# A change to a kernel

A Trainium2 kernel in raw Bass. Each change is traced through the code before it is run; then its result is given, and at the end why.

## The inputs

From the reference program:

~~~python
kernel_name = 'mk_macaron_d1_jaxref_r4_e3b5d6'
~~~

The reference program's inputs, by name, type and shape:

~~~text
L0_attn_x: float32 [2, 1024, 512]
L0_attn_Wq: float32 [512, 512]
L0_attn_Wk: float32 [512, 512]
L0_attn_Wv: float32 [512, 256]
L0_attn_Wgk1: float32 [512, 16]
L0_attn_Wgk2: float32 [16, 512]
L0_attn_bgk2: float32 [512]
L0_attn_Wg: float32 [512, 256]
L0_attn_Wnorm: float32 [64]
L0_attn_Wo: float32 [256, 512]
L0_ffn_gate_w: float32 [64, 512]
L0_ffn_mask_up_w: float32 [8, 512, 8]
L0_ffn_gate_proj_w: float32 [8, 352, 512]
L0_ffn_up_proj_w: float32 [8, 352, 512]
L0_ffn_down_proj_w: float32 [8, 512, 352]
L0_ffn_inv_map: int32 [8, 8]
~~~

## The kernel

This version passes the check below. Parts that the changes do not touch are left out, as marked.

~~~python
from contextlib import ExitStack
import numpy as np
import concourse.bass as bass
from concourse import mybir
ALU = mybir.AluOpType
ACT = mybir.ActivationFunctionType
AX = mybir.AxisListType
F32 = mybir.dt.float32
F32R = mybir.dt.float32r
I32 = mybir.dt.int32
P = 128
TOK = 2048
D = 512
KC = D // P
NB = 512
BLOCKS = TOK // NB
NT = NB // P
E = 64
HE = E // 2
G = 8
GS = E // G
I = 352
HALF = G * I // 2 // P
CH = 2 * HALF
TOPK = 8
H = 4
DV = 64
LOW = 16
CK = 64
NCK = NB // CK
EPS = 1e-5
SCALE = float(P) ** -0.5
NORM = 1.0 / 16.0
GW = 2 * P * KC
W_LO, W_M, WW = GW, 2 * GW, 2 * GW + 2 * P
SLABS = 7
S_V, S_G, S_QK, S_WO = 0, 1, 2, 6
PHASES = 8
BLK = (0, 1, 2, 0, 3, 1, 2, 3)
FINAL = (False, False, False, True, False, True, True, True)
ATT = {1: 0, 2: 1, 4: 2, 5: 3}
LN_R = (0, 1, 3, 5, 6, 8, 10, 11)
LN_T = (2, 4, 7, 9)
SLOTS = 3 * CH
def phase_a(b):
    return BLK.index(b)
def att_phase(t):
    return (1, 2, 4, 5)[t]
def build(nc, x, wgu, wdn, wat, w_gate, w_mup, w_gk1, w_gk2, bgk, wnorm, inv, c_id, c_mask, c_reset, c_iota, out):
    with ExitStack() as ctx:
        def sb(name, shape, dt=F32):
            return ctx.enter_context(nc.sbuf_tensor(name, shape, dt))
        def sem(name):
            return ctx.enter_context(nc.semaphore(name))
        scr_w = nc.dram_tensor("scr_w", (CH, P, WW), F32, kind="Internal").ap()
        scr_d = nc.dram_tensor("scr_d", (CH, P, 2 * D), F32, kind="Internal").ap()
        scr_s = nc.dram_tensor("scr_s", (2, G, NB), F32, kind="Internal").ap()
        scr_t = nc.dram_tensor("scr_t", (SLABS, P, 2 * GW), F32, kind="Internal").ap()
# ... lines 59 to 62 left out
        x_hi = sb("x_hi", [P, 2, KC, NB], F32R)
        x_lo = sb("x_lo", [P, 2, KC, NB], F32R)
# ... lines 65 to 72 left out
        gate_s = sb("gate_s", [P, KC, 2 * E], F32R)
        k1_s = sb("k1_s", [P, KC, P], F32R)
        gk2_s = sb("gk2_s", [P, D], F32R)
        zs = sb("zs", [P, NB], F32R)
        og = sb("og", [P, 2, 2, 2, P], F32R)
        bias = sb("bias", [P, H])
        wn = sb("wn", [P, DV])
        ident = sb("ident", [P, P])
        reset = sb("reset", [P, NB])
        perm = sb("perm", [E, E])
        perm_i = sb("perm_i", [E, E], I32)
        perm_w = sb("perm_w", [E, E])
        iota = sb("iota", [E, 1])
        stats = sb("stats", [P, NT, 6])
        mv = sb("mv", [P, NT, 2])
# ... lines 88 to 118 left out
        raw_k2 = k2t[:].rearrange("p a b -> p (a b)")
        xn = o_all[:].rearrange("p (a b) c -> p a (b c)", a=2)
        tb_flat = tb[:].rearrange("p a b -> p (a b)")
        r_a, r_b, r_c = (tb_flat[:, i * NT * E:(i + 1) * NT * E].rearrange("p (t e) -> p t e", t=NT) for i in range(3))
        route = tb_flat[:, 3 * NT * E:3 * NT * E + NT * 2 * P].rearrange("p (t c) -> p t c", t=NT)
        w_eT = tb_flat[0:E, 3 * NT * E + NT * 2 * P:3 * NT * E + NT * 2 * P + NB]
        e_pos, e_neg, e_rest = tb[:, 0:2, :], tb[:, 2:4, :], tb[:, 4:6, :]
        zmin, spl = tb[:, 0:4, :], b_all
        bank = [ctx.enter_context(nc.psum_tensor(f"bank{i}", [P, NB], F32)) for i in range(8)]
        YB, GB, UB, W0, W1 = bank[0:4], bank[4], bank[5], bank[6], bank[7]
        ld_id, ld_gate, ld_mup, ld_perm, ld_const, ld_mask = (
            sem(n) for n in ("ld_id", "ld_gate", "ld_mup", "ld_perm", "ld_const", "ld_mask"))
        ld_x = [sem(f"ld_x{i}") for i in range(5)]
        ld_x0 = [sem(f"ld_x0_{i}") for i in range(NT)]
        gate_hi_ok, gate_ok, decay_hi, decay_ok = (sem(n) for n in ("gate_hi_ok", "gate_ok", "decay_hi", "decay_ok"))
        raw_gu_in = [sem(f"raw_gu_in{i}") for i in range(2)]
        raw_d_in = [sem(f"raw_d_in{i}") for i in range(2)]
        raw_t_in = sem("raw_t_in")
        w_in = [sem(f"w_in{i}") for i in range(2)]
        d_in = [sem(f"d_in{i}") for i in range(2)]
        t_in = [sem(f"t_in{i}") for i in range(2)]
        st_w = [sem(f"st_w{i}") for i in range(2)]
# ... lines 141 to 147 left out
        pool_init, setup_hi, setup_lo, perm_ok = (sem(n) for n in ("pool_init", "setup_hi", "setup_lo", "perm_ok"))
        zero_ok = sem("zero_ok")
        g_ok, u_ok, d_used, sig_ok, t1_ok, t2_ok, a_hi_ok, a_lo_ok, x_ok = (
            sem(n) for n in ("g_ok", "u_ok", "d_used", "sig_ok", "t1_ok", "t2_ok", "a_hi_ok", "a_lo_ok", "x_ok"))
        stats_ok, mv_ok, ve_ok, rstd_ok, xn_ok, xT_ok, x_hi_ok, x_lo_ok = (
            sem(n) for n in ("stats_ok", "mv_ok", "ve_ok", "rstd_ok", "xn_ok", "xT_ok", "x_hi_ok", "x_lo_ok"))
        logit_ok, logit_cp, rmax_ok, exp_ok, top_ok, wT_ok, wT_cp, flat_ok, gmax_ok, gexp_ok, route_ok, routeT_ok, route_cp = (
            sem(n) for n in ("logit_ok", "logit_cp", "rmax_ok", "exp_ok", "top_ok", "wT_ok", "wT_cp", "flat_ok", "gmax_ok",
                             "gexp_ok", "route_ok", "routeT_ok", "route_cp"))
        dve_step = sem("dve_step")
        v_mm, g_mm, vt_ok, gt_ok, gtw_ok, z1_ok, zs_hi_ok, zs_ok, z_mm, zmin_ok, zabs_ok, zexp_ok, zln_ok = (
            sem(n) for n in ("v_mm", "g_mm", "vt_ok", "gt_ok", "gtw_ok", "z1_ok", "zs_hi_ok", "zs_ok", "z_mm", "zmin_ok",
                             "zabs_ok", "zexp_ok", "zln_ok"))
        scan_ok, rest_ok, e_ok, q_mm, k_mm, q_cp, k_cp, qe_ok, kd_ok, k2_ok = (
            sem(n) for n in ("scan_ok", "rest_ok", "e_ok", "q_mm", "k_mm", "q_cp", "k_cp", "qe_ok", "kd_ok", "k2_ok"))
        k2T_ok, k2_cp, sc_ok, sc_cp, sc_mask, upd_ok, state_ok, o_ok, o_cp, ms_ok, rr_ok, og_ok = (
            sem(n) for n in ("k2T_ok", "k2_cp", "sc_ok", "sc_cp", "sc_mask", "upd_ok", "state_ok", "o_ok", "o_cp", "ms_ok",
                             "rr_ok", "og_ok"))
        ogT_ok, og_hi_ok, og_lo_ok, wo_ok, x2_ok = (sem(n) for n in ("ogT_ok", "og_hi_ok", "og_lo_ok", "wo_ok", "x2_ok"))
        x_t = x.rearrange("(b t p) d -> b p t d", p=P, t=NT)
        out_t = out.rearrange("(b t p) d -> b p t d", p=P, t=NT)
        N_CONST = 10
        def wait(eng, s, v):
            if v > 0:
                eng.wait_ge(s, v)
        def cols(i, n=P):
            return slice(i * n, (i + 1) * n)
        def xr(b):
            return x_res[:, b % 3, :, :]
        def tr_bank(p, i):
            return YB[i] if p == 0 else W1
        def router_src(p):
            return q_all[:] if p == phase_a(3) else xr(BLK[p])
        def group_rows(c):
            j, half = c // 2, c % 2
            ends = [r for r in range(32, P, 32) if (j * P + r) % I == 0]
            return [(half * (G // 2) + (j * P + r0) // I, r0, r1) for r0, r1 in zip([0] + ends, ends + [P])]
        def s_fill(n):
            return 16 * sum(len(group_rows(i % CH)) for i in range(n % 2, n + 1, 2))
        def slab_at(t, s):
            n = t * SLABS + s
            return n % 2, n // 2 + 1
        block = ctx.enter_context(nc.Block())
        @block.sync
        def _(sp):
            def raw(c):
# ... lines 194 to 198 left out
            def raw_slab(s):
                wait(sp, t_lo_ok, s)
                sp.dma_start(raw_t, wat[s]).then_inc(raw_t_in, 16)
# ... lines 202 to 207 left out
            def load_d(p, c):
                n, half = p * CH + c, c % 2
                if p == 1 and c < 2:
                    sp.wait_ge(st_d[half], 16 * HALF)
                sp.wait_ge(d_used, n - 1)
                sp.dma_start(dt[:, half, :].bitcast(F32), scr_d[c]).then_inc(d_in[half], 16)
            for i in range(NT):
# ... lines 215 to 258 left out
            def store_d(c):
                pool.wait_ge(d_lo_ok, c + 1)
                pool.dma_start(scr_d[c], dt[:, c % 2, :].bitcast(F32)).then_inc(st_d[c % 2], 16)
            def store_t(s):
                pool.wait_ge(t_lo_ok, s + 1)
                pool.dma_start(scr_t[s], tw[:, s % 2, :].bitcast(F32)).then_inc(st_t[s % 2], 16)
            def load_t(t, s):
                slot, fill = slab_at(t, s)
                pool.dma_start(tw[:, slot, :].bitcast(F32), scr_t[s]).then_inc(t_in[slot], 16)
# ... lines 268 to 300 left out
            def rms(t, h):
                pool.wait_ge(ms_ok, t * H + h + 1)
                nc.gpsimd.tensor_tensor(rr[:], ms[:], mhalf[:], ALU.pow).then_inc(rr_ok, 1)
            def store_out(p):
                for i in range(NT):
                    pool.wait_ge(x_ok, p * NT + i + 1)
                    pool.dma_start(out_t[BLK[p]][:, i, :], xr(BLK[p])[:, i, :]).then_inc(st_out[i], 16)
# ... lines 308 to 333 left out
        def _(act):
            def copy(dst, src):
                return nc.scalar.activation(dst, src, ACT.Copy)
            def gu_hi(c):
                half = c % 2
                act.wait_ge(raw_gu_in[half], 16 * (c // 2 + 1))
                wait(act, u_ok, c - 1)
                wait(act, st_w[half], 16 * (c // 2))
                copy(wt[:, half, 0:GW], raw_gu[:, half, :]).then_inc(gu_hi_ok, 1)
            def d_hi(c):
                half = c % 2
                act.wait_ge(raw_d_in[half], 16 * (c // 2 + 1))
                wait(act, d_used, c - 1)
                wait(act, st_d[half], 16 * (c // 2))
                copy(dt[:, half, 0:D], raw_d[:, half, :]).then_inc(d_hi_ok, 1)
            def t_hi(s):
                act.wait_ge(raw_t_in, 16 * (s + 1))
                wait(act, st_t[s % 2], 16 * (s // 2))
                copy(tw[:, s % 2, 0:GW], raw_t).then_inc(t_hi_ok, 1)
            def m_top(c):
                act.wait_ge(m_raw_ok, c + 1)
                wait(act, u_ok, c - 1)
                wait(act, st_w[c % 2], 16 * (c // 2))
                copy(wt[:, c % 2, W_M:WW], m_raw).then_inc(m_top_ok, 1)
            def hi(r, i, s, b):
                act.wait_ge(xT_ok, r * NT + i + 1)
                copy(x_hi[:, s, :, cols(i)], b[:].rearrange("p (k c) -> p k c", k=KC)).then_inc(x_hi_ok, 1)
            def router(p, k):
                r = LN_R[p]
                if k in (32, 33, 35, 36):
                    i = (32, 33, 35, 36).index(k)
                    if i == 0 and p:
                        wait(act, u_ok, (p - 1) * CH)
                        if p - 1 in ATT:
                            act.wait_ge(k_mm, (ATT[p - 1] + 1) * H)
                    hi(r, i, p % 2, tr_bank(p, i))
                elif k == 38:
                    act.wait_ge(logit_ok, p + 1)
                    if p - 1 in ATT:
                        act.wait_ge(k2_ok, 2 * ATT[p - 1] + 2)
                    copy(r_a, W1[:].rearrange("p (t c) -> p t c", t=NT)[:, :, 0:E]).then_inc(logit_cp, 1)
                elif k == 39:
                    act.wait_ge(rmax_ok, p + 1)
                    nc.scalar.activation(r_b, r_b, ACT.Exp).then_inc(exp_ok, 1)
                elif k == 43:
                    act.wait_ge(wT_ok, p + 1)
                    copy(w_eT, W1[0:E, :]).then_inc(wT_cp, 1)
                elif k == 45:
                    act.wait_ge(gmax_ok, p + 1)
                    nc.scalar.activation(r_b, r_b, ACT.Exp).then_inc(gexp_ok, 1)
                elif k in (49, 50, 51):
                    i = k - 49
                    act.wait_ge(routeT_ok, p * 3 + i + 1)
                    if i == 0:
                        wait(act, u_ok, (p - 1) * CH)
                    b = YB[i + 1] if p == 0 else W1
                    if i < 2:
                        copy(softT[:, p % 2, i, :], b[:]).then_inc(route_cp, 1)
                    else:
                        wait(act, st_s, 16 * p)
                        copy(scal_row[:], b[0:G, :]).then_inc(route_cp, 1)
                        act.wait_ge(route_cp, 3 * (p + 1))
                        act.dma_start(scr_s[p % 2], scal_row[:]).then_inc(st_s, 16)
            def exps(t, pair):
                hs = slice(2 * pair, 2 * pair + 2)
                act.wait_ge(scan_ok, t * H + 2 * pair + 2)
                act.wait_ge(rest_ok, 2 * t + pair + 1)
                act.wait_ge(scan_ok, (t + 1) * H)
                wait(act, k2_ok, 2 * t + pair)
                nc.scalar.activation(e_pos, b_all[:, hs, :], ACT.Exp, scale=NORM).then_inc(e_ok, 1)
                nc.scalar.activation(e_neg, b_all[:, hs, :], ACT.Exp, scale=-NORM).then_inc(e_ok, 1)
                nc.scalar.activation(e_rest, e_rest, ACT.Exp, scale=NORM).then_inc(e_ok, 1)
            def attention(t, k, q):
# ... lines 407 to 412 left out
                elif k == 14:
                    act.wait_ge(z1_ok, t + 1)
                    wait(act, z_mm, t * H)
                    copy(zs[:], W1[:]).then_inc(zs_hi_ok, 1)
                elif k in (16, 17, 18, 19):
                    h = k - 16
                    act.wait_ge(z_mm, t * H + h + 1)
                    act.wait_ge(zmin_ok, t * H + h + 1)
                    if h == 0:
                        wait(act, sc_ok, t * H)
                    nc.scalar.activation(spl[:, h, :], (W1, W0)[h % 2][:], ACT.Abs, bias=bias[:, h:h + 1]).then_inc(zabs_ok, 1)
                    if h == H - 1:
                        act.wait_ge(zabs_ok, (t + 1) * H)
# ... lines 426 to 435 left out
                elif 22 <= k <= 29:
                    h = (k - 22) // 2
                    if k % 2 == 0:
                        act.wait_ge(q_mm, t * H + h + 1)
                        wait(act, o_ok, t * H)
                        copy(q_all[:, h, :], W1[:]).then_inc(q_cp, 1)
                    else:
                        act.wait_ge(k_mm, t * H + h + 1)
                        wait(act, k2T_ok, t * H)
                        copy(k_all[:, h, :], W0[:]).then_inc(k_cp, 1)
                    if k in (25, 29):
                        exps(t, k // 28)
                if k >= 30 and (k - 30) // 6 < H:
                    h = (k - 30) // 6
                    if (k - 30) % 6 == 0:
                        act.wait_ge(k2T_ok, t * H + h + 1)
                        wait(act, upd_ok, t * H + h)
                        copy(k2t[:], W0[:].rearrange("p (t c) -> p t c", t=NT)).then_inc(k2_cp, 1)
                    elif (k - 30) % 6 == 1:
                        act.wait_ge(sc_ok, t * H + h + 1)
                        wait(act, o_ok, t * H + h - 1)
                        if t == 0 and h == 0:
                            act.wait_ge(zero_ok, 3)
                        b = W0[:].rearrange("p (t c) -> p t c", t=NT)
                        copy(scm[0:CK, h % 2, :, 0:CK], b[0:CK, :, 0:CK])
                        copy(scm[CK:P, h % 2, :, CK:P], b[CK:P, :, CK:P]).then_inc(sc_cp, 1)
                if k in (40, 46, 52, 58):
                    h = (k - 40) // 6
# ... lines 464 to 467 left out
                    copy(o_all[0:CK, :, cols(h, DV)], b[0:CK, :, 0:DV])
                    copy(o_all[CK:P, :, cols(h, DV)], b[CK:P, :, DV:2 * DV]).then_inc(o_cp, 1)
                elif k in (61, 62, 63, 64):
                    i = k - 61
                    act.wait_ge(ogT_ok, t * NT + i + 1)
                    wait(act, wo_ok, t * NT + i - 1)
                    copy(og[:, i % 2, 0, :, :], W1[:, 0:2 * P].rearrange("p (v c) -> p v c", v=2)).then_inc(og_hi_ok, 1)
            def pieces(n):
                q, k = n // SLOTS, n % SLOTS
                if q in ATT:
                    attention(ATT[q], k, q)
                if q + 1 < PHASES:
                    router(q + 1, k)
            def load_s(n):
                p, c = n // CH, n % CH
                if c < 2:
                    act.wait_ge(st_s, 16 * (p + 1))
                for g, r0, r1 in group_rows(c):
                    act.dma_start(s_bc[r0:r1, n % 2, :], scr_s[p % 2, g, :].partition_broadcast(r1 - r0)).then_inc(s_in[n % 2], 16)
            def silu(n):
                act.wait_ge(g_ok, n + 1)
                wait(act, t1_ok, n)
                nc.scalar.activation(sig[:], GB[:], ACT.Silu).then_inc(sig_ok, 1)
            def round_a(n):
                act.wait_ge(t2_ok, n + 1)
                wait(act, d_used, n - 1)
                copy(a_hi[:, n % 2, :], act_t[:]).then_inc(a_hi_ok, 1)
            def decay_weights():
                act.wait_ge(ld_const, 16 * N_CONST)
                act.wait_ge(zero_ok, 1)
                k1v = k1_s[:].rearrange("p k (r a e) -> p k r a e", r=4, a=2)
                copy(k1v[:, :, :, 0, :], raw_k1.unsqueeze(2).broadcast_to([P, KC, 4, LOW]))
                copy(gk2_s[:], raw_k2).then_inc(decay_hi, 1)
            act.dma_start(ident[:], c_id).then_inc(ld_id, 16)
            act.dma_start(raw_gate, w_gate).then_inc(ld_gate, 16)
            act.dma_start(raw_mup.rearrange("p k h e -> p k (h e)"), w_mup).then_inc(ld_mup, 16)
# ... lines 504 to 507 left out
            act.wait_ge(ld_gate, 16)
            copy(gate_s[:, :, 0:E], raw_gate).then_inc(gate_hi_ok, 1)
            router(0, 35)
            router(0, 36)
# ... lines 512 to 524 left out
                router(0, k)
            m_top(0)
            for k in range(43, SLOTS):
                router(0, k)
            load_s(0)
            load_s(1)
            d_hi(0)
            for p in range(PHASES):
                for c in range(CH):
                    n = p * CH + c
                    silu(n)
                    pieces(3 * n)
                    pieces(3 * n + 1)
                    round_a(n)
                    if n + 2 < PHASES * CH:
                        load_s(n + 2)
                    if n == 1:
                        decay_weights()
                    pieces(3 * n + 2)
                    if p == 0:
                        if c + 2 < CH:
                            gu_hi(c + 2)
                        if c + 1 < CH:
                            m_top(c + 1)
                            d_hi(c + 1)
                        if c % 2 == 0 and c // 2 - 1 in range(SLABS):
                            t_hi(c // 2 - 1)
        @block.vector
        def _(dve):
            def tt(dst, a, b, op):
                return nc.vector.tensor_tensor(dst, a, b, op)
            steps = [0]
            def step(ins):
                steps[0] += 1
                ins.then_inc(dve_step, 1)
                dve.wait_ge(dve_step, steps[0])
            def bcast(ap, n):
                return ap.unsqueeze(len(ap.shape)).broadcast_to(list(ap.shape) + [n])
            def gu_lo(c):
                half = c % 2
                dve.wait_ge(gu_hi_ok, c + 1)
                tt(wt[:, half, W_LO:W_M], raw_gu[:, half, :], wt[:, half, 0:GW].bitcast(F32), ALU.subtract).then_inc(gu_lo_ok, 1)
            def d_lo(c):
                half = c % 2
                dve.wait_ge(d_hi_ok, c + 1)
                tt(dt[:, half, D:2 * D], raw_d[:, half, :], dt[:, half, 0:D].bitcast(F32), ALU.subtract).then_inc(d_lo_ok, 1)
            def t_lo(s):
                dve.wait_ge(t_hi_ok, s + 1)
                tt(tw[:, s % 2, GW:2 * GW], raw_t, tw[:, s % 2, 0:GW].bitcast(F32), ALU.subtract).then_inc(t_lo_ok, 1)
            def m_mask(c):
                dve.wait_ge(m_mm, c + 1)
                wait(dve, m_ok, c)
                if c == 0:
                    dve.wait_ge(ld_mask, 16)
                tt(m_raw.rearrange("p (a c) -> p a c", a=2), W0[:, 0:2 * P].rearrange("p (a c) -> p a c", a=2),
                   mask[:, c // 2, :].unsqueeze(1).broadcast_to([P, 2, P]), ALU.mult).then_inc(m_raw_ok, 1)
            def m_rest(c):
                half = c % 2
                dve.wait_ge(m_top_ok, c + 1)
                rows = slice(E, E + HE)
                tt(wt[rows, half, W_M:WW], m_raw[rows, :], wt[rows, half, W_M:WW].bitcast(F32),
                   ALU.subtract).then_inc(m_ok, 1)
            def stats_of(r, i, src):
                nc.vector.bn_stats(stats[:, i, :], src[:, i, :]).then_inc(stats_ok, 1)
                dve.wait_ge(stats_ok, r * NT + i + 1)
                nc.vector.bn_aggr(mv[:, i, :], stats[:, i, :]).then_inc(mv_ok, 1)
            def norm(r, i, src):
                dve.wait_ge(mv_ok, r * NT + i + 1)
                dve.wait_ge(rstd_ok, r * NT + i + 1)
                wait(dve, xT_ok, r * NT + i - 1)
                nc.vector.tensor_scalar(xn[:, i % 2, :], src[:, i, :], mv[:, i, 0:1], rstd[:, i:i + 1],
                                        ALU.subtract, ALU.mult).then_inc(xn_ok, 1)
            def low(r, i, s, b):
                dve.wait_ge(x_hi_ok, r * NT + i + 1)
                tt(x_lo[:, s, :, cols(i)], b[:].rearrange("p (k c) -> p k c", k=KC),
                   x_hi[:, s, :, cols(i)].bitcast(F32), ALU.subtract).then_inc(x_lo_ok, 1)
            def router(p, k):
                r, src = LN_R[p], router_src(p)
                r_g = [v.rearrange("p t (g s) -> p (t g) s", g=G) for v in (r_a, r_b, r_c)]
                mx, sm = r_m[:, 0:NT], r_s[:, 0:NT]
                if k == 28:
                    if not FINAL[p]:
                        dve.wait_ge(ld_x[BLK[p]], 16)
                    else:
                        dve.wait_ge(x2_ok, (BLK[p] + 1) * NT)
                    for i in range(NT):
                        stats_of(r, i, src)
                elif k == 31:
                    norm(r, 0, src)
                    norm(r, 1, src)
                elif k in (32, 33, 35, 36):
                    i = (32, 33, 35, 36).index(k)
                    low(r, i, p % 2, tr_bank(p, i))
                    if i < 2:
                        norm(r, i + 2, src)
                elif k == 38:
                    dve.wait_ge(logit_cp, p + 1)
                    step(tt(r_a, W1[:].rearrange("p (t c) -> p t c", t=NT)[:, :, E:2 * E], r_a, ALU.add))
                    step(nc.vector.tensor_reduce(mx, r_a, AX.X, ALU.max))
                    tt(r_b, r_a, bcast(mx, E), ALU.subtract).then_inc(rmax_ok, 1)
                elif k == 41:
                    dve.wait_ge(exp_ok, p + 1)
                    step(nc.vector.tensor_reduce(sm, r_b, AX.X, ALU.add))
                    step(nc.vector.reciprocal(sm, sm))
                    step(tt(r_a, r_b, bcast(sm, E), ALU.mult))
                    for i in range(NT):
                        ins = nc.vector.max(top[:, i, :], r_a[:, i, :])
                    step(ins)
                    for i in range(NT):
                        ins = nc.vector.match_replace(r_b[:, i, :], top[:, i, :], r_a[:, i, :], 0.0)
                    step(ins)
                    tt(r_c, r_a, r_b, ALU.subtract).then_inc(top_ok, 1)
                elif k == 44:
                    dve.wait_ge(flat_ok, p + 1)
                    step(nc.vector.tensor_copy(r_c, W1[:, 0:NT * E].rearrange("p (t e) -> p t e", t=NT)))
                    step(nc.vector.tensor_scalar(r_a, r_c, 0.0, -1e9, ALU.is_equal, ALU.mult))
                    step(tt(r_a, r_a, r_c, ALU.add))
                    step(nc.vector.tensor_reduce(r_m[:], r_g[0], AX.X, ALU.max))
                    tt(r_g[1], r_g[0], bcast(r_m[:], GS), ALU.subtract).then_inc(gmax_ok, 1)
                elif k == 46:
                    dve.wait_ge(gexp_ok, p + 1)
                    step(nc.vector.tensor_reduce(r_s[:], r_g[1], AX.X, ALU.add))
                    step(nc.vector.reciprocal(r_s[:], r_s[:]))
                    step(tt(r_g[0], r_g[1], bcast(r_s[:], GS), ALU.mult))
                    soft = r_a.rearrange("p t (h e) -> p t h e", h=2)
                    rs = route[:, :, 0:2 * P].rearrange("p t (h c) -> p t h c", h=2)
                    step(nc.vector.tensor_copy(rs[:, :, :, 0:HE].bitcast(F32R), soft))
                    tt(rs[:, :, :, HE:2 * HE], soft, rs[:, :, :, 0:HE], ALU.subtract)
                    nc.vector.tensor_copy(rs[:, :, :, 2 * HE:3 * HE], rs[:, :, :, 0:HE])
                    nc.vector.tensor_copy(rs[:, :, :, 3 * HE:4 * HE], rs[:, :, :, 0:HE])
                    nc.vector.tensor_reduce(scal[:].rearrange("p t g -> p (t g)"), r_g[2], AX.X, ALU.add).then_inc(route_ok, 1)
            def products(t, pair):
                hs = slice(2 * pair, 2 * pair + 2)
                dve.wait_ge(e_ok, 6 * t + 3 * pair + 3)
                dve.wait_ge(q_cp, t * H + 2 * pair + 2)
                dve.wait_ge(k_cp, t * H + 2 * pair + 2)
                nc.vector.tensor_copy(dec[:, hs, :], e_pos.rearrange("p h (c s) -> p h c s", s=CK)[:, :, :, CK - 1])
                nc.vector.scalar_tensor_tensor(q_all[:, hs, :], q_all[:, hs, :], SCALE, e_pos, ALU.mult, ALU.mult).then_inc(qe_ok, 1)
                tt(b_all[:, hs, :], k_all[:, hs, :], e_neg, ALU.mult).then_inc(kd_ok, 1)
                tt(k_all[:, hs, :], k_all[:, hs, :], e_rest, ALU.mult).then_inc(k2_ok, 1)
            def rest(t, pair):
                hs = slice(2 * pair, 2 * pair + 2)
                dve.wait_ge(scan_ok, t * H + 2 * pair + 2)
                b4 = b_all[:, hs, :].rearrange("p h (c s) -> p (h c) s", s=CK)
                tt(e_rest.rearrange("p h (c s) -> p (h c) s", s=CK), b4[:, :, CK - 1:CK].broadcast_to([P, 2 * NCK, CK]), b4,
                   ALU.subtract).then_inc(rest_ok, 1)
            def state_of(t, h):
                u = W0[:].rearrange("p (c v) -> p c v", v=DV)
                wait(dve, o_ok, t * H + h - 1)
                if t % 2 == 0:
                    step(nc.vector.memset(state[:, h % 2, 0, :], 0.0))
                else:
                    step(nc.vector.tensor_copy(state[:, h % 2, 0, :], carry[:, h, :]))
                dve.wait_ge(upd_ok, t * H + h + 1)
                for c in range(NCK):
                    new = state[:, h % 2, c + 1, :] if c + 1 < NCK else carry[:, h, :]
                    ins = nc.vector.scalar_tensor_tensor(new, state[:, h % 2, c, :], dec[:, h, c:c + 1], u[:, c, :], ALU.mult, ALU.add)
                    if c + 1 < NCK:
                        step(ins)
                    else:
                        ins.then_inc(state_ok, 1)
            def mean_square(t, h):
                o_h = o_all[:, :, cols(h, DV)]
                dve.wait_ge(o_cp, t * H + h + 1)
                wait(dve, og_ok, t * H + h)
                step(tt(sq[:], o_h, o_h, ALU.mult))
                step(nc.vector.tensor_reduce(ms[:], sq[:], AX.X, ALU.add))
                nc.vector.tensor_scalar(ms[:], ms[:], 1.0 / DV, EPS, ALU.mult, ALU.add).then_inc(ms_ok, 1)
# ... lines 693 to 699 left out
            def attention(t, k, q):
# ... lines 701 to 724 left out
                elif k == 14:
                    dve.wait_ge(zs_hi_ok, t + 1)
                    tt(zs[2 * LOW:4 * LOW, :], W1[2 * LOW:4 * LOW, :], zs[2 * LOW:4 * LOW, :].bitcast(F32),
                       ALU.subtract).then_inc(zs_ok, 1)
                elif k in (16, 17, 18, 19):
                    h = k - 16
                    dve.wait_ge(z_mm, t * H + h + 1)
                    if h == 0:
                        dve.wait_ge(routeT_ok, 3 * (q + 1))
                    nc.vector.tensor_scalar(zmin[:, h, :], (W1, W0)[h % 2][:], bias[:, h:h + 1], 0.0, ALU.add,
                                            ALU.min).then_inc(zmin_ok, 1)
# ... lines 736 to 739 left out
                elif k in (22, 23):
                    for h in (2 * k - 44, 2 * k - 43):
                        nc.vector.tensor_tensor_scan(b_all[:, h, :], reset[:], zmin[:, h, :], 0.0, ALU.mult, ALU.add).then_inc(scan_ok, 1)
                elif k == 24:
                    rest(t, 0)
                elif k == 26:
                    products(t, 0)
                    dve.wait_ge(k2_ok, 2 * t + 1)
                    rest(t, 1)
                elif k == 30:
                    products(t, 1)
                if k in (32, 38, 44, 50):
                    state_of(t, (k - 32) // 6)
                if k in (40, 46, 52, 58):
                    mean_square(t, (k - 40) // 6)
                if k in (42, 48, 54, 60):
                    gated(t, (k - 42) // 6)
                if k in (61, 62, 63, 64):
                    i = k - 61
                    dve.wait_ge(og_hi_ok, t * NT + i + 1)
                    tt(og[:, i % 2, 1, :, :], W1[:, 0:2 * P].rearrange("p (v c) -> p v c", v=2),
                       og[:, i % 2, 0, :, :].bitcast(F32), ALU.subtract).then_inc(og_lo_ok, 1)
                if k in (62, 63, 64, 65):
                    i = k - 62
                    dve.wait_ge(wo_ok, t * NT + i + 1)
                    tt(xb[:, i, :], W0[:], xb[:, i, :], ALU.add).then_inc(x2_ok, 1)
            def flush(p):
                xb = xr(BLK[p])
                dve.wait_ge(d_used, (p + 1) * CH)
                if p == phase_a(3):
                    dve.wait_ge(ld_x[4], 16)
                elif FINAL[p]:
                    dve.wait_ge(x2_ok, (BLK[p] + 1) * NT)
                elif p:
                    dve.wait_ge(ld_x[BLK[p]], 16)
                for i in range(NT):
                    nc.vector.scalar_tensor_tensor(xb[:, i, :], YB[i][:], 0.5, xb[:, i, :], ALU.mult, ALU.add).then_inc(x_ok, 1)
            def pieces(n):
                q, k = n // SLOTS, n % SLOTS
                if q == PHASES:
                    return
                if k == 2 and q:
                    flush(q - 1)
                if q in ATT:
                    attention(ATT[q], k, q)
                if q + 1 < PHASES:
                    router(q + 1, k)
            def gate(n):
                dve.wait_ge(u_ok, n + 1)
                wait(dve, a_lo_ok, n)
                dve.wait_ge(sig_ok, n + 1)
                tt(act_t[:], UB[:], sig[:], ALU.mult).then_inc(t1_ok, 1)
                dve.wait_ge(t1_ok, n + 1)
                dve.wait_ge(s_in[n % 2], s_fill(n))
                tt(act_t[:], s_bc[:, n % 2, :], act_t[:], ALU.mult).then_inc(t2_ok, 1)
            def rest_a(n):
                dve.wait_ge(t2_ok, n + 1)
                dve.wait_ge(a_hi_ok, n + 1)
                tt(a_lo[:, n % 2, :], act_t[:], a_hi[:, n % 2, :].bitcast(F32), ALU.subtract).then_inc(a_lo_ok, 1)
            def decay_rests():
                dve.wait_ge(decay_hi, 1)
                k1v = k1_s[:].rearrange("p k (r a e) -> p k r a e", r=4, a=2)
                tt(k1v[:, :, :, 1, :], raw_k1.unsqueeze(2).broadcast_to([P, KC, 4, LOW]), k1v[:, :, :, 0, :].bitcast(F32), ALU.subtract)
                rows = slice(4 * LOW, 6 * LOW)
                tt(gk2_s[rows, :], raw_k2[rows, :], gk2_s[rows, :].bitcast(F32), ALU.subtract).then_inc(decay_ok, 1)
            def first_stats(i):
                dve.wait_ge(ld_x0[i], 16)
                stats_of(LN_R[0], i, xr(0))
# ... lines 808 to 813 left out
            for i in range(NT):
# ... lines 815 to 817 left out
                if i == 2:
                    dve.wait_ge(gate_hi_ok, 1)
                    tt(gate_s[:, :, E:2 * E], raw_gate, gate_s[:, :, 0:E].bitcast(F32), ALU.subtract).then_inc(gate_ok, 1)
            dve.wait_ge(setup_hi, 2)
            for half in range(2):
                mp = mup[:, half, :, :].rearrange("p k (r e) -> p k r e", r=4)
                tt(mp[:, :, 3, :], raw_mup[:, :, half, :], mp[:, :, 0, :].bitcast(F32), ALU.subtract).then_inc(setup_lo, 1)
            gu_lo(0)
            gu_lo(1)
            dve.wait_ge(ld_perm, 32)
            nc.vector.tensor_copy(perm_w[:], perm_i[:]).then_inc(perm_ok, 1)
            dve.wait_ge(perm_ok, 1)
            nc.vector.tensor_scalar(perm[:], perm_w[:], 0.0, float(E), ALU.is_lt, ALU.mult).then_inc(perm_ok, 1)
            dve.wait_ge(perm_ok, 2)
            tt(perm[:], perm[:], perm_w[:], ALU.add).then_inc(perm_ok, 1)
            dve.wait_ge(perm_ok, 3)
            nc.vector.tensor_scalar(perm[:], perm[:], iota[:, 0:1], None, ALU.is_equal).then_inc(perm_ok, 1)
            for k in range(37, 43):
                router(0, k)
            m_mask(0)
            router(0, 43)
            router(0, 44)
            m_rest(0)
            for k in range(45, SLOTS):
                router(0, k)
            d_lo(0)
            for p in range(PHASES):
                for c in range(CH):
                    n = p * CH + c
                    gate(n)
                    pieces(3 * n + 1)
                    rest_a(n)
                    if n == 1:
                        decay_rests()
                    pieces(3 * n + 2)
                    if p == 0:
                        if c + 1 < CH:
                            m_mask(c + 1)
                            m_rest(c + 1)
                        if c + 2 < CH:
                            gu_lo(c + 2)
                        if c + 1 < CH:
                            d_lo(c + 1)
                        if c % 2 == 0 and c // 2 - 1 in range(SLABS):
                            t_lo(c // 2 - 1)
                    pieces(3 * n + 3)
            flush(PHASES - 1)
        @block.tensor
        def _(pe):
            mm = nc.tensor.matmul
            def three(dst, w, xs, start, stop):
                (wh, wl), (xh, xl) = w, xs
                mm(dst, wh, xh, start=start, stop=False)
                mm(dst, wl, xh, start=False, stop=False)
                return mm(dst, wh, xl, start=False, stop=stop)
            def xk(s, k, c=slice(0, NB)):
                return x_hi[:, s, k, c], x_lo[:, s, k, c]
            def turn(r, i, b):
                pe.wait_ge(xn_ok, r * NT + i + 1)
                for k in range(KC):
                    ins = nc.tensor.transpose(b[:, cols(k)], xn[:, i % 2, cols(k)], ident[:])
                ins.then_inc(xT_ok, 1)
            def router(p, k):
                r, s = LN_R[p], p % 2
                if k in (32, 33, 35, 36):
                    i = (32, 33, 35, 36).index(k)
                    if i == 0 and p:
                        pe.wait_ge(route_cp, 3 * p)
                        done = sum(q < p - 1 for q in ATT)
                        wait(pe, og_lo_ok, done * NT)
                        if p - 1 in ATT:
                            pe.wait_ge(q_cp, (ATT[p - 1] + 1) * H)
                    elif p:
                        pe.wait_ge(x_lo_ok, r * NT + i)
                    turn(r, i, tr_bank(p, i))
                elif k == 38:
                    pe.wait_ge(x_lo_ok, (r + 1) * NT)
                    for i in range(NT):
                        for kk in range(KC):
                            mm(W1[:, cols(i)], x_hi[:, s, kk, cols(i)], gate_s[:, kk, :], start=(kk == 0), stop=False)
                            ins = mm(W1[:, cols(i)], x_lo[:, s, kk, cols(i)], gate_s[:, kk, :], start=False, stop=(kk == KC - 1))
                    ins.then_inc(logit_ok, 1)
                elif k == 43:
                    pe.wait_ge(top_ok, p + 1)
                    for i in range(NT):
                        ins = nc.tensor.transpose(W1[0:E, cols(i)], r_c[:, i, :], ident[:])
                    ins.then_inc(wT_ok, 1)
                elif k == 44:
                    pe.wait_ge(wT_cp, p + 1)
                    for i in range(NT):
                        ins = mm(W1[:, cols(i, E)], w_eT[:, cols(i)], perm[:], start=True, stop=True)
                    ins.then_inc(flat_ok, 1)
                elif k in (49, 50, 51):
                    i = k - 49
                    pe.wait_ge(route_ok, p + 1)
                    if p:
                        if i == 0:
                            pe.wait_ge(gmax_ok, p + 1)
                        else:
                            pe.wait_ge(route_cp, 3 * p + i)
                    b = YB[i + 1] if p == 0 else W1
                    for j in range(NT):
                        if i < 2:
                            ins = nc.tensor.transpose(b[:, cols(j)], route[:, j, cols(i)], ident[:])
                        else:
                            ins = nc.tensor.transpose(b[0:G, cols(j)], scal[:, j, :], ident[:])
                    ins.then_inc(routeT_ok, 1)
            def attention(t, k, q):
                r, s = LN_T[t], (q + 1) % 2
# ... lines 927 to 965 left out
                elif k in (16, 17, 18, 19):
# ... lines 967 to 971 left out
                    else:
                        pe.wait_ge(zabs_ok, t * H + h - 1)
                    mm((W1, W0)[h % 2][:], gk2_s[:, cols(h)], zs[:], start=True, stop=True).then_inc(z_mm, 1)
                elif k in (20, 21):
                    n = k - 20
# ... lines 977 to 990 left out
                    hi, lo = slab(S_QK + h)
                    for kk in range(KC):
                        c = cols(is_k)
                        ins = three(b[:], (hi[:, kk, c], lo[:, kk, c]), xk(s, kk), kk == 0, kk == KC - 1)
                    ins.then_inc(done, 1)
                if k >= 30 and (k - 30) // 6 < H:
                    h, m = (k - 30) // 6, (k - 30) % 6
                    if m == 0:
                        pe.wait_ge(k2_ok, 2 * t + h // 2 + 1)
                        if h == 0:
                            pe.wait_ge(k_cp, (t + 1) * H)
                        elif h == 1:
                            pe.wait_ge(state_ok, t * H + 1)
# ... lines 1004 to 1053 left out
            def pieces(n):
                q, k = n // SLOTS, n % SLOTS
                if q in ATT:
                    attention(ATT[q], k, q)
                if q + 1 < PHASES:
                    router(q + 1, k)
            def weights(c):
                w = wt[:, c % 2, :]
                hi, lo = (w[:, i * GW:(i + 1) * GW].rearrange("p (k c) -> p k c", k=KC) for i in range(2))
                return hi, lo, w[:, W_M:WW]
            def masked(c):
                pe.wait_ge(gu_lo_ok, c + 1)
                wait(pe, m_raw_ok, c)
                hi, lo, _ = weights(c)
                for k in range(KC):
                    mm(W0[:, 0:2 * P], mup[:, c % 2, k, :], hi[:, k, :], start=(k == 0), stop=False)
                    ins = mm(W0[:, 0:2 * P], mup[:, c % 2, k, :], lo[:, k, :], start=False, stop=(k == KC - 1))
                ins.then_inc(m_mm, 1)
            def main(b, c0, p, c):
                hi, lo, _ = weights(c)
                for k in range(KC):
                    three(b[:], (hi[:, k, c0:c0 + P], lo[:, k, c0:c0 + P]), xk(p % 2, k), k == 0, False)
# ... lines 1076 to 1085 left out
            def down(n):
# ... lines 1087 to 1091 left out
                if c == 0 and p:
                    pe.wait_ge(x_ok, p * NT)
                pe.wait_ge(a_lo_ok, n + 1)
                w = dt[:, c % 2, :]
                for i in range(NT):
                    ins = three(YB[i][:], (a_hi[:, n % 2, cols(i)], a_lo[:, n % 2, cols(i)]), (w[:, 0:D], w[:, D:2 * D]), c == 0, c == CH - 1)
                ins.then_inc(d_used, 1)
            pe.wait_ge(ld_id, 16)
            for k in range(32, 37):
                router(0, k)
            pe.wait_ge(gate_ok, 1)
            router(0, 38)
            pe.wait_ge(setup_lo, 2)
            masked(0)
            main(GB, 0, 0, 0)
            main(UB, P, 0, 0)
            pe.wait_ge(perm_ok, 4)
            for k in range(43, SLOTS):
                router(0, k)
            for p in range(PHASES):
                if p == 0:
                    pe.wait_ge(x_lo_ok, NT)
                else:
                    pe.wait_ge(x_lo_ok, (LN_R[p] + 1) * NT)
                pe.wait_ge(route_cp, 3 * (p + 1))
                for c in range(CH):
                    n = p * CH + c
# ... lines 1119 to 1135 left out
def kernel(**inputs):
# ... lines 1137 to 1139 left out
    def fold(w):
        return w.reshape(-1, P, w.shape[1]).transpose(1, 0, 2)
    def inner(w):
        return w.reshape(2, HALF, P, KC, P).transpose(0, 1, 4, 3, 2)
# ... lines 1144 to 1170 left out
    args = [nc.dram_tensor(k, v.shape, mybir.dt.from_np(v.dtype), kind="ExternalInput").ap() for k, v in arrays.items()]
    out = nc.dram_tensor("out", (TOK, D), F32, kind="ExternalOutput").ap()
# ... lines 1173 to 1176 left out
~~~

## The check

Each version is built for the chip and then run in the instruction-level simulator with its race detector on. The run must end, and the outputs must be finite and agree with the reference within bounds. A version can fail by a data race, a semaphore race, a deadlock, NaN or inf, wrong values, a read of memory that it has not written, or a refusal by the build. The simulator fills memory that was never written with NaN and refuses most reads of bytes that still belong to an earlier tile. The race detector takes semaphore waits and drains, with what follows from them, as order. Queue order serves between TensorE's matmuls and transposes, except in the row-tile case below; on another engine it does not order a compute instruction's write after an earlier compute instruction's read, whatever the distance. It also counts as data races, when nothing orders them, two engines on one PSUM bank and 32-partition quadrant, reads included; two matmuls from different row tiles of one tiling mode into one bank and quadrant; and two Pool instructions in which different Q7 cores both read or both write the same 16 partitions, the cores being counted from each operand's start partition. A wait on an engine's compute instruction covers its earlier compute instructions. Most reads of SBUF or PSUM bytes last written under another tensor's name are refused, padding included.

## Change 1, to the kernel above

~~~diff
--- before.py
+++ after.py
@@ -78,6 +78,7 @@
         bias = sb("bias", [P, H])
         wn = sb("wn", [P, DV])
         ident = sb("ident", [P, P])
+        fold_m = sb("fold_m", [P, E])
         reset = sb("reset", [P, NB])
         perm = sb("perm", [E, E])
         perm_i = sb("perm_i", [E, E], I32)
@@ -122,6 +123,7 @@
         r_a, r_b, r_c = (tb_flat[:, i * NT * E:(i + 1) * NT * E].rearrange("p (t e) -> p t e", t=NT) for i in range(3))
         route = tb_flat[:, 3 * NT * E:3 * NT * E + NT * 2 * P].rearrange("p (t c) -> p t c", t=NT)
         w_eT = tb_flat[0:E, 3 * NT * E + NT * 2 * P:3 * NT * E + NT * 2 * P + NB]
+        lgT = tb_flat[:, 3 * NT * E + NT * 2 * P + NB:3 * NT * E + NT * 2 * P + 2 * NB]
         e_pos, e_neg, e_rest = tb[:, 0:2, :], tb[:, 2:4, :], tb[:, 4:6, :]
         zmin, spl = tb[:, 0:4, :], b_all
         bank = [ctx.enter_context(nc.psum_tensor(f"bank{i}", [P, NB], F32)) for i in range(8)]
@@ -131,6 +133,7 @@
         ld_x = [sem(f"ld_x{i}") for i in range(5)]
         ld_x0 = [sem(f"ld_x0_{i}") for i in range(NT)]
         gate_hi_ok, gate_ok, decay_hi, decay_ok = (sem(n) for n in ("gate_hi_ok", "gate_ok", "decay_hi", "decay_ok"))
+        fold_ok = sem("fold_ok")
         raw_gu_in = [sem(f"raw_gu_in{i}") for i in range(2)]
         raw_d_in = [sem(f"raw_d_in{i}") for i in range(2)]
         raw_t_in = sem("raw_t_in")
@@ -151,8 +154,8 @@
             sem(n) for n in ("g_ok", "u_ok", "d_used", "sig_ok", "t1_ok", "t2_ok", "a_hi_ok", "a_lo_ok", "x_ok"))
         stats_ok, mv_ok, ve_ok, rstd_ok, xn_ok, xT_ok, x_hi_ok, x_lo_ok = (
             sem(n) for n in ("stats_ok", "mv_ok", "ve_ok", "rstd_ok", "xn_ok", "xT_ok", "x_hi_ok", "x_lo_ok"))
-        logit_ok, logit_cp, rmax_ok, exp_ok, top_ok, wT_ok, wT_cp, flat_ok, gmax_ok, gexp_ok, route_ok, routeT_ok, route_cp = (
-            sem(n) for n in ("logit_ok", "logit_cp", "rmax_ok", "exp_ok", "top_ok", "wT_ok", "wT_cp", "flat_ok", "gmax_ok",
+        logit_ok, logit_cp, folded, rmax_ok, exp_ok, top_ok, wT_ok, wT_cp, flat_ok, gmax_ok, gexp_ok, route_ok, routeT_ok, route_cp = (
+            sem(n) for n in ("logit_ok", "logit_cp", "folded", "rmax_ok", "exp_ok", "top_ok", "wT_ok", "wT_cp", "flat_ok", "gmax_ok",
                              "gexp_ok", "route_ok", "routeT_ok", "route_cp"))
         dve_step = sem("dve_step")
         v_mm, g_mm, vt_ok, gt_ok, gtw_ok, z1_ok, zs_hi_ok, zs_ok, z_mm, zmin_ok, zabs_ok, zexp_ok, zln_ok = (
@@ -163,6 +166,7 @@
         k2T_ok, k2_cp, sc_ok, sc_cp, sc_mask, upd_ok, state_ok, o_ok, o_cp, ms_ok, rr_ok, og_ok = (
             sem(n) for n in ("k2T_ok", "k2_cp", "sc_ok", "sc_cp", "sc_mask", "upd_ok", "state_ok", "o_ok", "o_cp", "ms_ok",
                              "rr_ok", "og_ok"))
+        y_ok = sem("y_ok")
         ogT_ok, og_hi_ok, og_lo_ok, wo_ok, x2_ok = (sem(n) for n in ("ogT_ok", "og_hi_ok", "og_lo_ok", "wo_ok", "x2_ok"))
         x_t = x.rearrange("(b t p) d -> b p t d", p=P, t=NT)
         out_t = out.rearrange("(b t p) d -> b p t d", p=P, t=NT)
@@ -184,6 +188,8 @@
             return [(half * (G // 2) + (j * P + r0) // I, r0, r1) for r0, r1 in zip([0] + ends, ends + [P])]
         def s_fill(n):
             return 16 * sum(len(group_rows(i % CH)) for i in range(n % 2, n + 1, 2))
+        def step_of(k):
+            return (k - 30) % 6 - (31 <= k < 36)
         def slab_at(t, s):
             n = t * SLABS + s
             return n % 2, n // 2 + 1
@@ -371,8 +377,8 @@
                     act.wait_ge(logit_ok, p + 1)
                     if p - 1 in ATT:
                         act.wait_ge(k2_ok, 2 * ATT[p - 1] + 2)
-                    copy(r_a, W1[:].rearrange("p (t c) -> p t c", t=NT)[:, :, 0:E]).then_inc(logit_cp, 1)
-                elif k == 39:
+                    copy(lgT, W1[:]).then_inc(logit_cp, 1)
+                elif k == 40:
                     act.wait_ge(rmax_ok, p + 1)
                     nc.scalar.activation(r_b, r_b, ACT.Exp).then_inc(exp_ok, 1)
                 elif k == 43:
@@ -446,12 +452,12 @@
                     if k in (25, 29):
                         exps(t, k // 28)
                 if k >= 30 and (k - 30) // 6 < H:
-                    h = (k - 30) // 6
-                    if (k - 30) % 6 == 0:
+                    h, m = (k - 30) // 6, step_of(k)
+                    if m == 0:
                         act.wait_ge(k2T_ok, t * H + h + 1)
                         wait(act, upd_ok, t * H + h)
                         copy(k2t[:], W0[:].rearrange("p (t c) -> p t c", t=NT)).then_inc(k2_cp, 1)
-                    elif (k - 30) % 6 == 1:
+                    elif m == 1:
                         act.wait_ge(sc_ok, t * H + h + 1)
                         wait(act, o_ok, t * H + h - 1)
                         if t == 0 and h == 0:
@@ -528,11 +534,12 @@
                 router(0, k)
             load_s(0)
             load_s(1)
-            d_hi(0)
             for p in range(PHASES):
                 for c in range(CH):
                     n = p * CH + c
                     silu(n)
+                    if p == 0 and 0 < c < CH - 1:
+                        gu_hi(c + 1)
                     pieces(3 * n)
                     pieces(3 * n + 1)
                     round_a(n)
@@ -540,15 +547,13 @@
                         load_s(n + 2)
                     if n == 1:
                         decay_weights()
-                    pieces(3 * n + 2)
                     if p == 0:
-                        if c + 2 < CH:
-                            gu_hi(c + 2)
-                        if c + 1 < CH:
-                            m_top(c + 1)
-                            d_hi(c + 1)
+                        d_hi(c)
                         if c % 2 == 0 and c // 2 - 1 in range(SLABS):
                             t_hi(c // 2 - 1)
+                    pieces(3 * n + 2)
+                    if p == 0 and c + 1 < CH:
+                        m_top(c + 1)
         @block.vector
         def _(dve):
             def tt(dst, a, b, op):
@@ -617,11 +622,13 @@
                     low(r, i, p % 2, tr_bank(p, i))
                     if i < 2:
                         norm(r, i + 2, src)
-                elif k == 38:
-                    dve.wait_ge(logit_cp, p + 1)
-                    step(tt(r_a, W1[:].rearrange("p (t c) -> p t c", t=NT)[:, :, E:2 * E], r_a, ALU.add))
-                    step(nc.vector.tensor_reduce(mx, r_a, AX.X, ALU.max))
-                    tt(r_b, r_a, bcast(mx, E), ALU.subtract).then_inc(rmax_ok, 1)
+                elif k == 39:
+                    dve.wait_ge(folded, p + 1)
+                    if p - 1 in ATT:
+                        dve.wait_ge(k2_ok, 2 * ATT[p - 1] + 2)
+                    logits = W1[:, 0:NT * E].rearrange("p (t e) -> p t e", t=NT)
+                    step(nc.vector.tensor_reduce(mx, logits, AX.X, ALU.max))
+                    tt(r_b, logits, bcast(mx, E), ALU.subtract).then_inc(rmax_ok, 1)
                 elif k == 41:
                     dve.wait_ge(exp_ok, p + 1)
                     step(nc.vector.tensor_reduce(sm, r_b, AX.X, ALU.add))
@@ -748,8 +755,8 @@
                     rest(t, 1)
                 elif k == 30:
                     products(t, 1)
-                if k in (32, 38, 44, 50):
-                    state_of(t, (k - 32) // 6)
+                if k >= 30 and (k - 30) // 6 < H and step_of(k) == 2:
+                    state_of(t, (k - 30) // 6)
                 if k in (40, 46, 52, 58):
                     mean_square(t, (k - 40) // 6)
                 if k in (42, 48, 54, 60):
@@ -765,7 +772,6 @@
                     tt(xb[:, i, :], W0[:], xb[:, i, :], ALU.add).then_inc(x2_ok, 1)
             def flush(p):
                 xb = xr(BLK[p])
-                dve.wait_ge(d_used, (p + 1) * CH)
                 if p == phase_a(3):
                     dve.wait_ge(ld_x[4], 16)
                 elif FINAL[p]:
@@ -773,6 +779,10 @@
                 elif p:
                     dve.wait_ge(ld_x[BLK[p]], 16)
                 for i in range(NT):
+                    if i + 1 < NT:
+                        dve.wait_ge(y_ok, p * (NT - 1) + i + 1)
+                    else:
+                        dve.wait_ge(d_used, (p + 1) * CH)
                     nc.vector.scalar_tensor_tensor(xb[:, i, :], YB[i][:], 0.5, xb[:, i, :], ALU.mult, ALU.add).then_inc(x_ok, 1)
             def pieces(n):
                 q, k = n // SLOTS, n % SLOTS
@@ -825,6 +835,8 @@
             gu_lo(0)
             gu_lo(1)
             dve.wait_ge(ld_perm, 32)
+            dve.wait_ge(ld_id, 16)
+            tt(fold_m[:], ident[:, 0:E], ident[:, E:P], ALU.add).then_inc(fold_ok, 1)
             nc.vector.tensor_copy(perm_w[:], perm_i[:]).then_inc(perm_ok, 1)
             dve.wait_ge(perm_ok, 1)
             nc.vector.tensor_scalar(perm[:], perm_w[:], 0.0, float(E), ALU.is_lt, ALU.mult).then_inc(perm_ok, 1)
@@ -840,26 +852,24 @@
             m_rest(0)
             for k in range(45, SLOTS):
                 router(0, k)
-            d_lo(0)
             for p in range(PHASES):
                 for c in range(CH):
                     n = p * CH + c
+                    if p == 0 and 0 < c < CH - 1:
+                        gu_lo(c + 1)
                     gate(n)
                     pieces(3 * n + 1)
                     rest_a(n)
                     if n == 1:
                         decay_rests()
-                    pieces(3 * n + 2)
                     if p == 0:
-                        if c + 1 < CH:
-                            m_mask(c + 1)
-                            m_rest(c + 1)
-                        if c + 2 < CH:
-                            gu_lo(c + 2)
-                        if c + 1 < CH:
-                            d_lo(c + 1)
+                        d_lo(c)
                         if c % 2 == 0 and c // 2 - 1 in range(SLABS):
                             t_lo(c // 2 - 1)
+                    pieces(3 * n + 2)
+                    if p == 0 and c + 1 < CH:
+                        m_mask(c + 1)
+                        m_rest(c + 1)
                     pieces(3 * n + 3)
             flush(PHASES - 1)
         @block.tensor
@@ -892,11 +902,15 @@
                     turn(r, i, tr_bank(p, i))
                 elif k == 38:
                     pe.wait_ge(x_lo_ok, (r + 1) * NT)
+                    for kk in range(KC):
+                        mm(W1[:], gate_s[:, kk, :], x_hi[:, s, kk, :], start=(kk == 0), stop=False)
+                        ins = mm(W1[:], gate_s[:, kk, :], x_lo[:, s, kk, :], start=False, stop=(kk == KC - 1))
+                    ins.then_inc(logit_ok, 1)
+                elif k == 39:
+                    pe.wait_ge(logit_cp, p + 1)
                     for i in range(NT):
-                        for kk in range(KC):
-                            mm(W1[:, cols(i)], x_hi[:, s, kk, cols(i)], gate_s[:, kk, :], start=(kk == 0), stop=False)
-                            ins = mm(W1[:, cols(i)], x_lo[:, s, kk, cols(i)], gate_s[:, kk, :], start=False, stop=(kk == KC - 1))
-                    ins.then_inc(logit_ok, 1)
+                        ins = mm(W1[:, cols(i, E)], lgT[:, cols(i)], fold_m[:], start=True, stop=True)
+                    ins.then_inc(folded, 1)
                 elif k == 43:
                     pe.wait_ge(top_ok, p + 1)
                     for i in range(NT):
@@ -994,7 +1008,7 @@
                         ins = three(b[:], (hi[:, kk, c], lo[:, kk, c]), xk(s, kk), kk == 0, kk == KC - 1)
                     ins.then_inc(done, 1)
                 if k >= 30 and (k - 30) // 6 < H:
-                    h, m = (k - 30) // 6, (k - 30) % 6
+                    h, m = (k - 30) // 6, step_of(k)
                     if m == 0:
                         pe.wait_ge(k2_ok, 2 * t + h // 2 + 1)
                         if h == 0:
@@ -1095,6 +1109,8 @@
                 w = dt[:, c % 2, :]
                 for i in range(NT):
                     ins = three(YB[i][:], (a_hi[:, n % 2, cols(i)], a_lo[:, n % 2, cols(i)]), (w[:, 0:D], w[:, D:2 * D]), c == 0, c == CH - 1)
+                    if c == CH - 1 and i + 1 < NT:
+                        ins.then_inc(y_ok, 1)
                 ins.then_inc(d_used, 1)
             pe.wait_ge(ld_id, 16)
             for k in range(32, 37):
@@ -1103,6 +1119,8 @@
             router(0, 38)
             pe.wait_ge(setup_lo, 2)
             masked(0)
+            pe.wait_ge(fold_ok, 1)
+            router(0, 39)
             main(GB, 0, 0, 0)
             main(UB, P, 0, 0)
             pe.wait_ge(perm_ok, 4)
~~~

### Trace

1. The hunks in order.
- `fold_m` [P, E] F32 is added, 256 B per partition.
- `lgT` is a new view of `tb_flat`.
- `fold_ok`, `folded` and `y_ok` are new semaphores.
- `step_of(k)` is a new slot map.
- ACT router: k=38 copies the whole of W1 to `lgT`, and the exp moves from k=39 to 40.
- ACT and PE attention take `m = step_of(k)`. DVE `state_of` runs where `step_of(k) == 2`.
- ACT loop: `gu_hi(c + 1)` comes early, `d_hi(c)` and `t_hi` come before slot 3n+2, and `m_top` comes after it.
- DVE router: k=38 becomes k=39, reading folded logits from W1.
- `flush` waits per bank on `y_ok`.
- DVE setup writes `fold_m`. The DVE loop is reordered like the ACT one.
- PE router: k=38 has swapped operands, and k=39 folds into W1.
- `down` increments `y_ok`. The prologue adds `router(0, 39)`.

2. Constants: HALF = 8*352/2/128 = 11, CH = 22, SLOTS = 66. `lgT` starts at 768+1024+512 = 2304 and ends at 2816. `e_rest = tb[:, 4:6, :]` shows at least 6*512 = 3072 columns, so the view fits. It lies beside `w_eT` (1792 to 2304) without overlap.

3. Are the swapped logits right? `gate_s[:, kk, :]` is [128,128] stationary and `x_hi[:, s, kk, :]` is [128,512] moving, both F32R. The result is [128, 512], which is one bank. Rows 0..63 hold the hi part and rows 64..127 the lo part. The group has one start at kk=0 and one stop. `fold_m = ident[:, 0:E] + ident[:, E:P]` is 1 at row e and at row e+64. `mm(W1[:, cols(i, E)], lgT[:, cols(i)], fold_m[:])` therefore gives [token, expert] = hi + lo, with F32 on both sides like the `w_eT`/`perm` matmul. The four outputs use disjoint columns with one matmul each, so clearing the bank's bits loses nothing.

4. Order around W1: PE k=39 waits `logit_cp, p + 1`, so ACT's read is finished. DVE waits `folded, p + 1`. The next PE write shown, at k=43, waits `top_ok`, which follows both DVE reads through `step`, `rmax_ok` and `exp_ok`. Closed for the router's own traffic.

5. Order around `tb`: ACT's write of `lgT` overlaps `e_rest`. It keeps `wait_ge(k2_ok, 2 * ATT[p - 1] + 2)`. DVE's write of `r_b` lies over `e_pos`, which DVE itself read, so queue order would not serve. The added `dve.wait_ge(k2_ok, 2 * ATT[p - 1] + 2)` covers it. Whether the raw views also alias these columns is in omitted lines.

6. `fold_m`: DVE waits `ld_id` before reading `ident`. PE waits `fold_ok, 1` before `router(0, 39)`. Written before its first read.

7. `flush`: for p=0, i=0 it waits `y_ok >= 1`, which comes from the last `three` on YB[0] at c=21. i=3 waits `d_used, 22`. For p=1 the values are 4, 5, 6, then 44. Three increments per phase match `p * (NT - 1)`. While DVE reads YB[0], PE may write YB[1], a different bank. The next phase's writes wait `x_ok, p * NT`. This is sound.

8. Weight pipeline in phase 0: gu 0 and 1 precede the loop. At c=1, `gu_hi(2)` waits `u_ok >= 1`. At c=20, `gu_hi(21)` is the last. m_top(c+1) and m_mask(c+1) still run for c up to 20. `d_hi(c)` and `d_lo(c)` cover 0..21 in order, `d_hi(c)` waiting `d_used >= c-1`. Slabs 0..6 come at c=2..14 as before. The order of the loads and of PE's phase-0 body is partly left out. The printed lines show no cycle.

9. Now `return (k - 30) % 6 - (31 <= k < 36)`, by hand:
- k=30: 0 - 0 = 0
- k=31: 1 - 1 = 0
- k=32: 1
- k=33: 2
- k=34: 3
- k=35: 4
- k=36: 0, k=37: 1, k=38: 2, as before.

Head 0 thus has two slots with m = 0. Is slot 30 excluded by anything? The ACT guard is `if k >= 30 and (k - 30) // 6 < H`, which admits k=30 with h=0. PE has the same guard. Nothing excludes it.

10. Following ACT for t=0 (q=1), k=30: it waits `k2T_ok >= 1`, copies W0 to `k2t` and increments `k2_cp` to 1. At k=31 the same branch runs again: it waits `k2T_ok >= 1`, already met, copies W0 again and raises `k2_cp` to 2.

11. Following PE: at k=30, m == 0 waits `k2_ok, 1` and `k_cp, 4`. The branch then makes the k2 transposes that ACT reads in W0; their lines are cut, but ACT's wait on `k2T_ok` and read of W0 fix what they produce. At k=31 the branch runs again with identical wait values, all already met, and writes W0 a second time. Does a wait put this second write after ACT's copies? The printed waits concern `k2_ok` and `k_cp`, which ACT passed before slot 30. Even an unseen wait with a value based on h=0 could not cover both copies, since both slots compute the same number. On the other side, ACT's second copy waits only for count 1, which the first transpose round satisfies, while PE's second round is the one raising it to 2.

12. So PE's second write of W0 and ACT's second read have no order in either direction, and probably neither has the first read. That is one bank and the same quadrants on two engines, a PSUM conflict as well as overlapping bytes.

13. Later effects: `k2T_ok` runs one ahead, so for h=1 ACT's wait of 2 is met before head 1 is transposed. `k2_cp` also runs ahead. Counts that are too high satisfy `wait_ge` early, so they point to races and stale values rather than a hang. DVE has m == 2 once for head 0, at k=33, so `state_ok` is not doubled.

14. Ranking: phase 0 shows no fault in the printed lines. The first attention, in phase 1, meets the doubled m = 0 slot on every schedule. The expected first report is a data race on W0 between the repeated PE transposes and ACT's `copy(k2t[:], W0...)`. Wrong values would follow only if the race went unreported. Omitted PE lines leave a small doubt.

Verdict before the run: it fails with a data race (chance of passing: 4 in 100).

### Result

The version failed with a data race.

~~~text
PsumBankConflict: PSUM bank conflict (core 0): Activation READ(bank6) and the earlier PE WRITE(bank6) both use PSUM bank 6, partitions 0-31, and nothing orders them: the earlier instruction is PE instruction #1730 and engine Activation is only synchronized with PE instructions through #1713.
Prior Instruction I-9253 :  PE Matmult out=[dt.float32@bank6_set+384:[[512, 128], [1, 128]]] in=[dt.float32@ident_set:[[128, 128], [1, 128]], dt.float32@k_all_set+384:[[2048, 128], [1, 128]]] start_tensor_calc=True stop_tensor_calc=True is_transpose=True tile_size=(128, 128) tile_position=(0, 0)  update:S[k2T_ok]++1
Current Instruction I-1930 : ACT Activation wait:S[k2T_ok]>=1 out=[dt.float32@k2t_set:[[512, 128], [1, 512]]] in=[dt.float32@bank6_set:[[512, 128], [1, 512]], 0, 1, 0] func=ActivationFunctionType.Copy  update:S[k2_cp]++1
~~~

## Trying a fix

Step 12 found it. The message's prior instruction, PE #1730, transposes `k_all` into bank6 (`W0`). The current one, ACT's `k2t` copy, waits `k2T_ok` >= 1, which reaches only PE #1713. Slot 30 must map outside 0..5 so that head 0 runs each step once, in slots 31 to 35.

~~~diff
--- before.py
+++ after.py
@@ -190,5 +190,5 @@
             return 16 * sum(len(group_rows(i % CH)) for i in range(n % 2, n + 1, 2))
         def step_of(k):
-            return (k - 30) % 6 - (31 <= k < 36)
+            return (k - 30) % 6 - (30 <= k < 36)
         def slab_at(t, s):
             n = t * SLABS + s
~~~

Slot 30 now gives -1, which no printed branch takes, and slots 31 to 35 give 0 to 4. PE, ACT and DVE share the map, so `k2T_ok` and `k2_cp` rise once per head and the delay of head 0 stays. Risks: a left-out PE branch that takes -1 or needs step 5 for head 0, left-out Pool work tied to the old slots, or a later fault in attention that the first one hid. Chance of passing: 87 in 100.

The patched version passed the check.

The pass confirms that `step_of` alone caused the race, and it shows no second fault behind it in the simulator; the patched version was not run on a chip. It cures the fault: head 0's first step runs once. "Slot 30 must map outside 0..5" is too strong, since slot 31 could have given way instead. "Each step once" covers steps 0 to 4; head 0 has no step 5, as already in change 1, and its transposes move to slot 31.

## Why change 1 failed

The deciding rule comes from the check: two engines on one PSUM bank and quadrant need an order, and a wait whose count an earlier round already supplies gives none against a later round that does not itself wait for the reader. Before the change the same ACT copy and wait were protected by one `m == 0` slot per head. The Trainium skill's PSUM page says that a TensorE write meeting a ScalarE read there raises `PSUM_COLLISION` and mostly corrupts the read, so a chip is exposed too (not run).

The trace in hindsight. The forecast was right. Step 9 decided it by tabulating `step_of` and finding two slots with m = 0, and steps 10 to 12 then named the pair that the message reports.

Steps 8 and 11 rested partly on left-out PE lines. The message settles step 11's inference about what PE writes: it prints a transpose of `k_all` into bank6. Step 12's "probably neither has the first read" stays open, since the message does not say which copy it met. Step 13's early counts for head 1 follow from the code but were not tested on their own. The patched version changes `step_of` alone, and its pass supports the closures of steps 3 to 8 in the simulator.

To carry over. When a change remaps loop slots to pipeline steps by arithmetic, tabulate every slot and check that each step whose waits assume one round per head runs once per head. A step whose compute instructions rewrite a buffer that another engine reads may run again only if waits or drains, with what follows from them, order the second round after the readers of the first, and its own readers after that round.
